# A change to a kernel

A Trainium2 kernel in raw Bass. Each change is traced through the code before it is run; then its result is given, and at the end why.

## The inputs

From the reference program:

~~~python
kernel_name = 'mk_hybrid_d1_jaxref_r8_7be352'
~~~

The reference program's inputs, by name, type and shape:

~~~text
L0_attn_a_x: float32 [2, 512, 256]
L0_attn_a_qkv: float32 [256, 768]
L0_attn_a_o_proj: float32 [256, 256]
L0_attn_a_gamma: float32 [256]
L0_attn_a_beta: float32 [256]
L0_attn_b_D_param: float32 [256]
L0_attn_b_log_dt: float32 [256]
L0_attn_b_A_real_log: float32 [256, 8]
L0_attn_b_A_imag: float32 [256, 8]
L0_attn_b_C_re: float32 [256, 8]
L0_attn_b_C_im: float32 [256, 8]
L0_ffn_gate_w: float32 [256, 768]
L0_ffn_up_w: float32 [256, 768]
L0_ffn_down_w: float32 [768, 256]
L0_ffn_gate_scale: float32 [768]
L0_ffn_up_scale: float32 [768]
L0_ffn_down_scale: float32 [256]
~~~

## The kernel

This version passes the check below. Parts that the changes do not touch are left out, as marked.

~~~python
from contextlib import ExitStack
import numpy as np
import concourse.bass as bass
from concourse import mybir
F32 = mybir.dt.float32
F16 = mybir.dt.float16
BF16 = mybir.dt.bfloat16
U32 = mybir.dt.uint32
I32 = mybir.dt.int32
ALU = mybir.AluOpType
ACT = mybir.ActivationFunctionType
AX_X = mybir.AxisListType.X
P = 128
EPS = 1e-5
MASKED = -3.0e38
WARM_UP = 14
WARM_BETWEEN = 8
ROUND = 1.5 * 2.0**23
FP8_LARGEST = 464.0
LOG2E = float(np.float32(np.log2(np.e)))
LN2_HI = 0.693145751953125
LN2_LO = float(np.log(2.0) - LN2_HI)
TWO_PI = [6.28125, 0.0019340515136718750, float(2 * np.pi - 6.28125 - 0.0019340515136718750)]
PI_BELOW = float(np.nextafter(np.float32(np.pi), np.float32(0)))
def hybrid_layer(nc, x, qkv, o_proj, gamma, beta, d_param, log_dt, a_real_log, a_imag, c_re, c_im,
                 gate_w, up_w, down_w, gate_scale, up_scale, down_scale, out):
    B, S, H = x.shape
    KEY = qkv.shape[1] // 3
    I = gate_w.shape[1]
    N = a_imag.shape[1]
    T = S // P
    C = H // P
    M = I // P
    K = B * T
    HN = C * N
    assert KEY == H and C == 2 and T == 4 and B == 2 and H * 2 == 512
    ctx = ExitStack()
    with ctx:
        def sb(name, shape, dt=F32):
            return ctx.enter_context(nc.sbuf_tensor(name, shape, dt))
        def sem(name):
            return ctx.enter_context(nc.semaphore(name))
# ... lines 43 to 51 left out
        qkv_sb = sb("qkv_sb", [P, C, 3 * KEY])
        wo_sb = sb("wo_sb", [P, C, H])
        w_turned = sb("w_turned", [P, 3, C, H])
        wqk = sb("wqk", [P, C, H])
        wvo = sb("wvo", [P, C, H])
        xn_cols = sb("xn_cols", [P, B, C, S])
        g_cols = sb("g_cols", [P, B, C, S])
        v_rows = sb("v_rows", [P, B, T, H])
# ... lines 60 to 75 left out
        down_scale_all = sb("down_scale_all", [P, H])
        ident = sb("ident", [P, P])
        ident16 = sb("ident16", [P, P], BF16)
        ones = sb("ones", [P, P])
        ones16 = sb("ones16", [P, 2], BF16)
        mask = sb("mask", [P, P], BF16)
        neg_half = sb("neg_half", [P, K])
        pos_half = sb("pos_half", [P, M])
        param_rows = sb("param_rows", [4 * C, P])
        params = sb("params", [P, 4 * C])
        gammas, betas, log_dts, d_params = (params[:, C * n:C * n + C] for n in range(4))
        scale_rows = sb("scale_rows", [2 * M, P])
        scales = sb("scales", [P, 2 * M])
        gate_scales, up_scales = scales[:, 0:M], scales[:, M:2 * M]
        stats = sb("stats", [P, 4, K, 6])
        mean_var = sb("mean_var", [P, 4, K, 2])
        var_eps = sb("var_eps", [P, 5, K])
# ... lines 93 to 104 left out
        FUSED = 4
        fused = sb("fused", [P, FUSED, S])
        f_head = sb("f_head", [P, M, S], F16)
        f_tail = sb("f_tail", [P, M, S], F16)
        s4d_in = sb("s4d_in", [P, 4, HN])
        e_in = sb("e_in", [P, HN + C])
        s4d = sb("s4d", [P, 40, HN + C])
        two_k = sb("two_k", [P, HN + C], I32)
        taps = sb("taps", [P, 2, C])
        taps_all = sb("taps_all", [P, 2, H])
        x_lag = sb("x_lag", [P, T, H])
        psum = ctx.enter_context(nc.psum_tensor("psum", [P, 8, 512], F32))
        x_loaded = [sem(f"x_loaded{n}") for n in range(K // 2)]
        q_loaded, k_loaded, v_loaded, wo_loaded = sem("q_loaded"), sem("k_loaded"), sem("v_loaded"), sem("wo_loaded")
        params_loaded, scales_loaded = sem("params_loaded"), sem("scales_loaded")
        a_loaded, c_loaded = sem("a_loaded"), sem("c_loaded")
        angle_ready, omega_loaded = sem("angle_ready"), sem("omega_loaded")
        w_loaded = [sem("gate_loaded"), sem("up_loaded"), sem("down_loaded")]
        down_scale_loaded = sem("down_scale_loaded")
        taps_spread, taps_loaded, out_stored = sem("taps_spread"), sem("taps_loaded"), sem("out_stored")
        pool_step = sem("pool_step")
        ident_ready, consts_ready = sem("ident_ready"), sem("consts_ready")
        params_turned, params_ready = sem("params_turned"), sem("params_ready")
        scales_turned, scales_ready = sem("scales_turned"), sem("scales_ready")
        dve_step = sem("dve_step")
        stats_ready = [sem(f"stats_ready{n}") for n in range(4)]
        rstd_ready = [sem(f"rstd_ready{n}") for n in range(4)]
        shift_ready = [sem(f"shift_ready{n}") for n in range(4)]
        std_ready, z2_ready, mean_back = sem("std_ready"), sem("z2_ready"), sem("mean_back")
        z_ready, z_by_act, z_turned = sem("z_ready"), sem("z_by_act"), sem("z_turned")
        xn_by_act, xn_by_dve = sem("xn_by_act"), sem("xn_by_dve")
        w_turned_pe, w_turned_ready = sem("w_turned_pe"), sem("w_turned_ready")
        wqk_made, wvo_made, wqk_ready, wvo_ready = sem("wqk_made"), sem("wvo_made"), sem("wqk_ready"), sem("wvo_ready")
        g_made, g_by_act, g_by_dve = sem("g_made"), sem("g_by_act"), sem("g_by_dve")
        v_made, v_by_act, v_by_dve = sem("v_made"), sem("v_by_act"), sem("v_by_dve")
# ... lines 140 to 153 left out
        f_tail_by_pool, f_tail_by_dve = sem("f_tail_by_pool"), sem("f_tail_by_dve")
        down_made, down_read = sem("down_made"), sem("down_read")
        x2_ready, x3_ready, lag_ready, x4_by_pool, x4_by_dve = sem("x2_ready"), sem("x3_ready"), sem("lag_ready"), sem("x4_by_pool"), sem("x4_by_dve")
        tanh_in, tanh_out, trig_in, trig_out, magnitude_ready, taps_ready = sem("tanh_in"), sem("tanh_out"), sem("trig_in"), sem("trig_out"), sem("magnitude_ready"), sem("taps_ready")
        POOL_TAILS = [(1, 3, 4), (1, 2, 4), (1, 2, 4), (1, 3, 4)]
        DVE_TAILS = [tuple(m for m in range(M) if m not in tiles) for tiles in POOL_TAILS]
        BANK_WT, BANK_WQK, BANK_WVO, BANK_PARAMS, BANK_SCALES, BANK_NORMS = [4, 5, 3], 2, 3, 7, 4, 5
        BANK_Z = [[0, 1], [4, 5]]
        BANK_G = [[6, 7], [0, 1]]
        BANK_V = [[2, 3], [4, 5]]
        BANK_S, BANK_PT, BANK_O = [6, 7], [2, 3], [0, 1]
        raws = (gate_raw, up_raw, down_raw)
        I_ALL = slice(0, C * I)
        def flat(tensor):
            return tensor[:].rearrange("p c n -> p (c n)")
        lifted = (flat(x2)[:, I_ALL], flat(scaled_down)[:, I_ALL], flat(down_raw))
        BANK_H, BANK_GATE, BANK_UP, BANK_DOWN = [4, 5], [6, 2], [7, 3], [0, 1]
# ... lines 171 to 175 left out
        def _(sp):
            def load_x(n):
                sp.dma_start(x_in[:, 2 * n:2 * n + 2, :], x_tiles[:, 2 * n:2 * n + 2, :]).then_inc(x_loaded[n], 16)
            def load_chunks(to, array, loaded):
                sp.dma_start(to, array.rearrange("(c p) n -> p c n", p=P)).then_inc(loaded, 16)
            def load_rows(to, vectors, loaded):
                at = 0
                for vector in vectors:
                    n = vector.shape[0] // P
                    sp.dma_start(to[at:at + n, :], vector.rearrange("(m p) -> m p", p=P)).then_inc(loaded, 16)
                    at += n
            load_x(0)
            load_chunks(qkv_sb[:, :, 0:KEY], qkv[:, 0:KEY], q_loaded)
            load_x(1)
            load_chunks(qkv_sb[:, :, KEY:2 * KEY], qkv[:, KEY:2 * KEY], k_loaded)
            load_rows(param_rows, (gamma, beta, log_dt, d_param), params_loaded)
            load_chunks(qkv_sb[:, :, 2 * KEY:], qkv[:, 2 * KEY:], v_loaded)
            load_x(2)
            load_x(3)
            load_chunks(wo_sb[:], o_proj, wo_loaded)
            load_rows(scale_rows, (gate_scale, up_scale), scales_loaded)
            load_chunks(gate_raw[:], gate_w, w_loaded[0])
            load_chunks(up_raw[:], up_w, w_loaded[1])
            load_chunks(down_raw[:], down_w, w_loaded[2])
            sp.dma_start(down_scale_all[:], down_scale.partition_broadcast(P)).then_inc(down_scale_loaded, 16)
            def store(tiles):
                sp.dma_start(out_tiles[:, tiles, :], x4[:, tiles, :]).then_inc(out_stored, 16)
            for k in (0, 2):
                sp.wait_ge(x4_by_pool, k + 2)
                store(slice(k, k + 2))
            for t in (0, 2):
                sp.wait_ge(x4_by_pool, T + t // 2 + 1)
                sp.wait_ge(x4_by_dve, t // 2 + 1)
                store(slice(T + t, T + t + 2))
            sp.wait_ge(out_stored, 16 * (K // 2))
        @block.gpsimd
        def _(pool):
            count = [0]
            def step(ins):
                count[0] += 1
                ins.then_inc(pool_step, 1)
                pool.wait_ge(pool_step, count[0])
            step(pool.memset(ident[:], 0.0))
            pool.affine_select(out=ident[:], in_=ident[:], compare_op=ALU.not_equal, fill=1.0, base=0,
                               pattern=[[-1, P]], channel_multiplier=1).then_inc(ident_ready, 1)
            step(pool.memset(neg_half[:], -0.5))
            def load_s4d(n, array, loaded):
                pool.dma_start(s4d_in[:, n, :].rearrange("p (c n) -> p c n", c=C),
                               array.rearrange("(c p) n -> p c n", p=P)).then_inc(loaded, 16)
            def inverse_std(n, k, count=1, twice=False, negative_mean=False, with_std=False):
                pool.wait_ge(stats_ready[n], k + count)
# ... lines 227 to 242 left out
            def mark(ins):
                count[0] += 1
                ins.then_inc(pool_step, 1)
            def settle():
                pool.wait_ge(pool_step, count[0])
            at = lambda n: s4d[:, n, 0:HN]
            omega, cr, ci, decay = s4d_in[:, 1, :], s4d_in[:, 2, :], s4d_in[:, 3, :], at(7)
            def product(n, left, right, op=ALU.mult):
                mark(pool.tensor_tensor(at(n), left, right, op))
            def taps_begin():
# ... lines 253 to 293 left out
            def taps_end():
                parts = [s4d[:, n, 0:HN].rearrange("p (c n) -> p c n", c=C) for n in (33, 37)]
                width = N
                while width > 1:
                    width //= 2
                    for part in parts:
                        mark(pool.tensor_tensor(part[:, :, 0:width], part[:, :, 0:width], part[:, :, width:2 * width], ALU.add))
                    settle()
                mark(pool.tensor_scalar(s4d[:, 38, 0:C], parts[0][:, :, 0], 2.0, 1.0, ALU.mult, ALU.mult))
                settle()
                pool.tensor_tensor(taps[:, 0, :], s4d[:, 38, 0:C], d_params, ALU.add)
                pool.tensor_scalar(taps[:, 1, :], parts[1][:, :, 0], 2.0, 1.0, ALU.mult, ALU.mult).then_inc(taps_ready, 1)
            def constants():
                load_s4d(2, c_re, c_loaded)
                load_s4d(3, c_im, c_loaded)
                pool.memset(pos_half[:], 0.5)
                pool.memset(ones16[:], 1.0)
                pool.memset(ones[:], 1.0)
                step(pool.memset(mask[:], 0.0))
                pool.affine_select(out=mask[:], in_=mask[:], compare_op=ALU.is_ge, fill=MASKED, base=0,
                                   pattern=[[-1, P]], channel_multiplier=1)
                pool.tensor_copy(ident16[:], ident[:]).then_inc(consts_ready, 1)
            def x_plus_scales():
                step(pool.tensor_scalar(var_eps[:, 4, :], mean_var[:, 0, :, 1], EPS, 1.0, ALU.add, ALU.mult))
                step(pool.tensor_tensor(rstd[:, 4, :], var_eps[:, 4, :], neg_half[:], ALU.pow))
                pool.tensor_scalar(one_rstd[:], rstd[:, 4, :], 1.0, 1.0, ALU.add, ALU.mult)
                step(pool.tensor_tensor(mean_rstd[:, 0, :], mean_var[:, 0, :, 0], rstd[:, 4, :], ALU.mult))
                pool.tensor_scalar(neg_x_plus[:], mean_rstd[:, 0, :], -1.0, 1.0, ALU.mult,
                                   ALU.mult).then_inc(x_plus_scales_ready, 1)
            pieces = [slice(S * n, S * n + S) for n in range(C * I // S)]
            def round_weight(w, rounded, ready):
                pool.wait_ge(grid_ready, w + 1)
                for part in pieces:
                    mark(pool.tensor_tensor(lifted[w][:, part], flat(raws[w])[:, part], grid[w][:, part], ALU.add))
                settle()
                for part in pieces:
                    last = pool.tensor_tensor(flat(rounded)[:, part], lifted[w][:, part], grid[w][:, part], ALU.subtract)
                last.then_inc(ready, 1)
            def angle_squares():
                pool.wait_ge(trig_in, 1)
                mark(pool.tensor_tensor(at(27), decay, decay, ALU.mult))
                mark(pool.tensor_tensor(at(28), omega, omega, ALU.mult))
                pool.wait_ge(trig_out, 1)
                pool.tensor_scalar(at(15), at(10), -1.0, 1.0, ALU.mult, ALU.add)
                mark(pool.tensor_scalar(at(14), at(10), 2.0, 1.0, ALU.mult, ALU.mult))
                settle()
                pool.tensor_tensor(at(28), at(27), at(28), ALU.add).then_inc(angle_ready, 1)
# ... lines 341 to 363 left out
            def tail(n, m):
                pool.wait_ge(f_head_ready, M * n + m + 1)
                pool.tensor_tensor(f_tail[:, m, :], fused[:, m % FUSED, :], f_head[:, m, :],
                                   ALU.subtract).then_inc(f_tail_by_pool, 1)
            def residual(n, new, old, tiles, ready):
                for k in tiles:
                    pool.wait_ge(down_read, K * n + k + 1)
                    pool.tensor_tensor(new[:, k, :], scaled_down[:, k, :], old[:, k, :], ALU.add).then_inc(ready, 1)
            def lag_tap(t):
                pool.wait_ge(taps_loaded, 1)
                pool.wait_ge(z2_ready, t + 1)
                pool.tensor_tensor(x_lag[:, t, :], normed[:, t, :], taps_all[:, 1, :], ALU.mult).then_inc(lag_ready, 1)
# ... lines 376 to 398 left out
        @block.scalar
        def _(act):
            def turned(w):
                act.wait_ge(w_turned_pe, w + 1)
                act.activation(w_turned[:, w, :, :].rearrange("p c n -> p (c n)"), psum[:, BANK_WT[w], :],
                               ACT.Copy).then_inc(w_turned_ready, 1)
            def xn_chunk(b):
                act.wait_ge(params_ready, 1)
                act.wait_ge(z_turned, C * b + 1)
                act.activation(xn_cols[:, b, 0, :], psum[:, BANK_Z[b][0], :], ACT.Identity, scale=gammas[:, 0:1],
                               bias=betas[:, 0:1]).then_inc(xn_by_act, 1)
            def g_part(b):
                act.wait_ge(g_made, C * b + 1)
                act.activation(g_cols[:, b, 0, :], psum[:, BANK_G[b][0], :], ACT.Copy,
                               scale=float(KEY) ** -0.5).then_inc(g_by_act, 1)
            def v_part(b):
                act.wait_ge(v_made, 2 * b + 1)
                act.activation(v_rows[:, b, 0:2, :].rearrange("p t n -> p (t n)"), psum[:, BANK_V[b][0], :],
                               ACT.Copy).then_inc(v_by_act, 1)
            act.dma_start(e_in[:, 0:HN].rearrange("p (c n) -> p c n", c=C),
                          a_real_log.rearrange("(c p) n -> p c n", p=P)).then_inc(a_loaded, 16)
            with nc.allow_non_contiguous_dma(reason="256 time steps, one per partition"):
                act.dma_start(e_in[:, HN:HN + C], log_dt.rearrange("(c p) -> p c", p=P)).then_inc(a_loaded, 16)
            act.dma_start(s4d_in[:, 1, :].rearrange("p (c n) -> p c n", c=C),
                          a_imag.rearrange("(c p) n -> p c n", p=P)).then_inc(omega_loaded, 16)
            turned(0)
            turned(1)
            act.wait_ge(tanh_in, 1)
            act.activation(s4d[:, 3, :], s4d[:, 2, :], ACT.Tanh, scale=0.5).then_inc(tanh_out, 1)
            act.wait_ge(wqk_made, 1)
            act.activation(wqk[:].rearrange("p c n -> p (c n)"), psum[:, BANK_WQK, :], ACT.Copy).then_inc(wqk_ready, 1)
            xn_chunk(0)
            turned(2)
            for k in range(T, K):
                act.wait_ge(shift_ready[0], k - T + 1)
                act.activation(normed[:, k, :], x_in[:, k, :], ACT.Identity, scale=rstd[:, 0, k:k + 1],
                               bias=neg_mean_rstd[:, 0, k:k + 1]).then_inc(z_by_act, 1)
            g_part(0)
            act.wait_ge(wvo_made, 1)
            act.activation(wvo[:].rearrange("p c n -> p (c n)"), psum[:, BANK_WVO, :], ACT.Copy).then_inc(wvo_ready, 1)
            xn_chunk(1)
            act.wait_ge(trig_in, 1)
            act.activation(s4d[:, 10, 0:HN], s4d[:, 8, 0:HN], ACT.Tanh, scale=0.5)
            act.activation(s4d[:, 11, 0:HN], s4d[:, 9, 0:HN], ACT.Sin)
            act.activation(s4d[:, 12, 0:HN], s4d[:, 9, 0:HN], ACT.Sin, scale=0.5).then_inc(trig_out, 1)
            v_part(0)
            act.wait_ge(scales_turned, 1)
            act.activation(scales[:], psum[:, BANK_SCALES, 0:2 * M], ACT.Copy).then_inc(scales_ready, 1)
            def square_weights(w):
                act.wait_ge(w_loaded[w], 16)
                act.activation(square[w][:], flat(raws[w]), ACT.Square).then_inc(squares_ready, 1)
            def add_norm(k):
                act.wait_ge(x_plus_scales_ready, 1)
                act.activation(x_plus[:, k, :], x_in[:, k, :], ACT.Identity, scale=one_rstd[:, k:k + 1],
                               bias=neg_x_plus[:, k:k + 1]).then_inc(x_plus_ready, 1)
            def normalise(n, k, source):
                t = k % T
                act.wait_ge(shift_ready[n], k + 1)
                act.activation(h_rows[:, k % T, :], source[:, k, :], ACT.Identity, scale=rstd[:, n, k:k + 1],
                               bias=neg_mean_rstd[:, n, k:k + 1]).then_inc(h_ready[t // 2], 1)
            def exp_scores(k):
                W = P * (k % T + 1)
                act.wait_ge(max_ready, k + 1)
                if k >= 2:
                    act.wait_ge(probs_turned, k - 1)
                act.activation(probs[:, k % 2, 0:W], psum[:, BANK_S[k % 2], 0:W], ACT.Exp,
                               bias=neg_max[:, k:k + 1], accum_out=row_sum[:, k:k + 1]).then_inc(probs_ready, 1)
            def copy_probs(k):
                W = P * (k % T + 1)
                act.wait_ge(probs_turned, k + 1)
                if k >= 2:
                    act.wait_ge(attn_made, k - 1)
                act.activation(probs_cols[:, k % 2, 0:W], psum[:, BANK_PT[k % 2], 0:W],
                               ACT.Copy).then_inc(probs_cols_ready, 1)
            def copy_h(n):
                for c in range(C):
                    act.wait_ge(h_turned, C * n + c + 1)
                    act.activation(h_head[:, c, :], psum[:, BANK_H[c], :], ACT.Copy).then_inc(h_head_ready, 1)
            square_weights(0)
            exp_scores(0)
# ... lines 479 to 496 left out
            def gate(n, m):
                act.wait_ge(gate_made, M * n + m + 1)
                act.activation(gated[:, m % 2, :], psum[:, BANK_GATE[m % 2], :], ACT.Silu,
                               scale=gate_scales[:, m:m + 1]).then_inc(gated_ready, 1)
            def head(n, m):
                act.wait_ge(fused_ready, M * n + m + 1)
                act.activation(f_head[:, m, :], fused[:, m % FUSED, :], ACT.Copy).then_inc(f_head_ready, 1)
            def copy_taps():
                act.wait_ge(taps_spread, 1)
                act.activation(taps_all[:].rearrange("p k h -> p (k h)"), psum[:, BANK_DOWN[1], :],
                               ACT.Copy).then_inc(taps_loaded, 1)
            def z_rows(k):
                act.wait_ge(shift_ready[2], k + 1)
                act.activation(normed[:, k, :], x2[:, k, :], ACT.Identity, scale=rstd[:, 2, k:k + 1],
                               bias=neg_mean_rstd[:, 2, k:k + 1]).then_inc(z2_ready, 1)
            def put_mean_back(k):
                act.activation(x3[:, k, :], x3[:, k, :], ACT.Identity, scale=1.0,
                               bias=mean_var[:, 2, k, 0:1]).then_inc(mean_back, 1)
            for n in range(2 * B):
# ... lines 516 to 555 left out
                head(n, 5)
        @block.vector
        def _(dve):
            count = [0]
            def step(ins):
                count[0] += 1
                ins.then_inc(dve_step, 1)
                dve.wait_ge(dve_step, count[0])
            def mark(ins):
                count[0] += 1
                ins.then_inc(dve_step, 1)
            def settle():
                dve.wait_ge(dve_step, count[0])
            def tile_stats(n, tiles, source):
                for k in tiles:
                    mark(dve.bn_stats(stats[:, n, k, :], source[:, k, :]))
                settle()
                for k in tiles:
                    dve.bn_aggr(mean_var[:, n, k, :], stats[:, n, k, :]).then_inc(stats_ready[n], 1)
            def normalise(tiles):
                for k in tiles:
                    dve.wait_ge(rstd_ready[0], k + 1)
                    dve.tensor_scalar(normed[:, k, :], x_in[:, k, :], mean_var[:, 0, k, 0:1], rstd[:, 0, k:k + 1],
                                      ALU.subtract, ALU.mult).then_inc(z_ready, 1)
            def first_stats(k):
                dve.wait_ge(x_loaded[k // 2], 16)
                tile_stats(0, [k, k + 1], x_in)
            def xn_chunk(b):
                dve.wait_ge(params_ready, 1)
                dve.wait_ge(z_turned, C * b + 2)
                dve.tensor_scalar(xn_cols[:, b, 1, :], psum[:, BANK_Z[b][1], :], gammas[:, 1:2], betas[:, 1:2],
                                  ALU.mult, ALU.add).then_inc(xn_by_dve, 1)
            def g_chunk(b):
                dve.wait_ge(g_made, C * b + 2)
                dve.tensor_scalar(g_cols[:, b, 1, :], psum[:, BANK_G[b][1], :], float(KEY) ** -0.5, None,
                                  ALU.mult).then_inc(g_by_dve, 1)
            def v_half(b):
                dve.wait_ge(v_made, 2 * b + 2)
                dve.tensor_copy(v_rows[:, b, 2:4, :].rearrange("p t n -> p (t n)"),
                                psum[:, BANK_V[b][1], :]).then_inc(v_by_dve, 1)
            W2 = HN + C
            st = lambda n, w=HN: s4d[:, n, 0:w]
            def exp_reduce():
                dve.wait_ge(a_loaded, 32)
                step(dve.tensor_scalar(st(0, W2), e_in[:], LOG2E, ROUND, ALU.mult, ALU.add))
                step(dve.tensor_scalar(st(0, W2), st(0, W2), -ROUND, None, ALU.add))
                step(dve.scalar_tensor_tensor(out=st(1, W2), in0=st(0, W2), scalar=-LN2_HI, in1=e_in[:], op0=ALU.mult, op1=ALU.add))
                step(dve.scalar_tensor_tensor(out=st(2, W2), in0=st(0, W2), scalar=-LN2_LO, in1=st(1, W2), op0=ALU.mult, op1=ALU.add))
                step(dve.tensor_scalar(st(4, W2), st(0, W2), -127.0, 128.0, ALU.max, ALU.min))
                dve.tensor_scalar(two_k[:], st(4, W2), 127.0, 2.0**23, ALU.add, ALU.mult).then_inc(tanh_in, 1)
            def exp_finish():
                dve.wait_ge(tanh_in, 1)
                dve.wait_ge(tanh_out, 1)
                step(dve.tensor_scalar(st(4, W2), st(3, W2), -1.0, 1.0, ALU.mult, ALU.add))
                step(dve.reciprocal(st(5, W2), st(4, W2)))
                step(dve.scalar_tensor_tensor(out=st(6, W2), in0=st(3, W2), scalar=1.0, in1=st(5, W2), op0=ALU.add, op1=ALU.mult))
                step(dve.tensor_tensor(st(7, W2), st(6, W2), two_k[:].bitcast(F32), ALU.mult))
            def exp_times_dt():
                dve.wait_ge(omega_loaded, 16)
                for c in range(C):
                    dt = s4d[:, 7, HN + c:HN + c + 1]
                    cs = slice(N * c, N * c + N)
                    dve.tensor_scalar(s4d[:, 8, cs], s4d[:, 7, cs], dt, -1.0, ALU.mult, ALU.mult)
                    mark(dve.tensor_scalar(s4d[:, 13, cs], s4d_in[:, 1, cs], dt, None, ALU.mult))
                settle()
            def reduce_angle():
                step(dve.tensor_scalar(st(14), st(13), 1.0 / (2.0 * np.pi), ROUND, ALU.mult, ALU.add))
                step(dve.tensor_scalar(st(14), st(14), -ROUND, None, ALU.add))
                for part in TWO_PI:
                    step(dve.scalar_tensor_tensor(out=st(13), in0=st(14), scalar=-part, in1=st(13), op0=ALU.mult, op1=ALU.add))
                dve.tensor_scalar(st(9), st(13), -PI_BELOW, PI_BELOW, ALU.max, ALU.min).then_inc(trig_in, 1)
            def magnitude():
                dve.wait_ge(angle_ready, 1)
                dve.reciprocal(st(16), st(15))
                dve.reciprocal(st(29), st(28)).then_inc(magnitude_ready, 1)
            def weight_grid(w):
                dve.wait_ge(w_loaded[w], 16)
                step(dve.tensor_scalar(grid[w][:].bitcast(U32), flat(raws[w]).bitcast(U32), 0x7F800000, None, ALU.bitwise_and))
                dve.tensor_scalar(grid[w][:], grid[w][:], 2.0**-6, 1.5 * 2.0**20, ALU.max, ALU.mult).then_inc(grid_ready, 1)
            halves = [slice(M * H // 2 * n, M * H // 2 * (n + 1)) for n in range(2)]
            def lift_down():
                dve.wait_ge(grid_ready, 3)
                for part in halves:
                    mark(dve.tensor_tensor(flat(down_raw)[:, part], flat(down_raw)[:, part], grid[2][:, part], ALU.add))
            def lower_down():
                settle()
                for part in halves:
                    last = dve.tensor_tensor(flat(down_q)[:, part], flat(down_raw)[:, part], grid[2][:, part], ALU.subtract)
                last.then_inc(down_rounded, 1)
            def largest_weight(w):
                rounded = (gate16, up16, down_q)[w]
                mark(dve.tensor_reduce(largest[:, w:w + 1], flat(rounded), AX_X, ALU.max, apply_absolute_value=True))
            def mark_beyond():
                settle()
                step(dve.tensor_reduce(largest[:, 3:4], largest[:, 0:3], AX_X, ALU.max))
                dve.tensor_scalar(beyond[:, 0:1], largest[:, 3:4], FP8_LARGEST, None, ALU.is_gt).then_inc(beyond_ready, 1)
# ... lines 652 to 659 left out
            def read_norms():
                dve.wait_ge(norms_made, 1)
                mark(dve.tensor_scalar(bound[:, 0, :], psum[:, BANK_NORMS, 0:M], 2.26, 5e-4, ALU.mult, ALU.add))
                dve.tensor_scalar(bound[:, 1, :], psum[:, BANK_NORMS, M:2 * M], 2.26, 5e-4, ALU.mult,
                                  ALU.add).then_inc(norms_read, 1)
# ... lines 665 to 674 left out
            def fit_powers():
                dve.wait_ge(bound_ready, 1)
                step(dve.tensor_scalar(bound[:, 5, :].bitcast(U32), bound[:, 4, :].bitcast(U32), 0x7F800000, None, ALU.bitwise_and))
                step(dve.tensor_scalar(bound[:, 6, :], bound[:, 5, :], 2.0**-80, 2.0**-14, ALU.max, ALU.mult))
                step(dve.reciprocal(bound[:, 7, :], bound[:, 6, :]))
                dve.tensor_tensor(up_scales_fit[:], up_scales, bound[:, 7, :], ALU.mult).then_inc(fit_ready, 1)
            def h_tails(n):
                for c in range(C):
                    dve.wait_ge(h_head_ready, C * n + c + 1)
                    dve.tensor_tensor(h_tail[:, c, :], psum[:, BANK_H[c], :], h_head[:, c, :],
                                      ALU.subtract).then_inc(h_tail_ready, 1)
            def row_max(k):
                dve.wait_ge(scores_made, k + 1)
                dve.tensor_reduce(neg_max[:, k:k + 1], psum[:, BANK_S[k % 2], 0:P * (k % T + 1)], AX_X, ALU.max,
                                  negate=True).then_inc(max_ready, 1)
            def attention_out(k):
# ... lines 691 to 693 left out
                dve.wait_ge(x_plus_ready, k + 1)
                dve.scalar_tensor_tensor(out=x1[:, k, :], in0=psum[:, BANK_O[k % 2], 0:H], scalar=inv_sum[:, k:k + 1],
                                         in1=x_plus[:, k, :], op0=ALU.mult, op1=ALU.add).then_inc(x1_ready, 1)
                dve.wait_ge(x1_ready, k + 1)
                tile_stats(1, [k], x1)
            first_stats(0)
            normalise((0, 1))
            first_stats(2)
            exp_reduce()
            normalise((2, 3))
            dve.wait_ge(params_turned, 1)
            dve.tensor_copy(params[:], psum[:, BANK_PARAMS, 0:4 * C]).then_inc(params_ready, 1)
            exp_finish()
            xn_chunk(0)
            first_stats(T)
            first_stats(T + 2)
            exp_times_dt()
            reduce_angle()
            weight_grid(0)
            g_chunk(0)
            weight_grid(1)
            xn_chunk(1)
            weight_grid(2)
            lift_down()
            row_max(0)
            v_half(0)
            lower_down()
            g_chunk(1)
# ... lines 722 to 738 left out
            def ffn_scale(j):
                k, t = j % K, j % T
                dve.wait_ge(down_made, j // 2 + 1)
                dve.tensor_tensor(scaled_down[:, k, :], psum[:, BANK_DOWN[t // 2], H * (t % 2):H * (t % 2) + H],
                                  down_scale_all[:], ALU.mult).then_inc(down_read, 1)
            def x2_stats(tiles):
                dve.wait_ge(x2_ready, tiles[-1] + 1)
                tile_stats(2, tiles, x2)
            def x3_stats(tiles):
                dve.wait_ge(x3_ready, tiles[-1] + 1)
                tile_stats(3, tiles, x3)
# ... lines 750 to 775 left out
            def tail(n, m):
                dve.wait_ge(f_head_ready, M * n + m + 1)
                dve.tensor_tensor(f_tail[:, m, :], fused[:, m % FUSED, :], f_head[:, m, :],
                                  ALU.subtract).then_inc(f_tail_by_dve, 1)
            for n in range(2 * B):
# ... lines 781 to 807 left out
                for m in range(M):
                    if n == 0 or m > 0:
                        fuse(n, m)
                    if n == 3 and m == 1:
                        tail(n, 0)
                    if m in DVE_TAILS[n] and (n == 0 or m > 0):
                        tail(n, m)
                    if n == 0 and m == 1:
                        dve.wait_ge(gate_up_ready, 2)
                        largest_weight(1)
                    if n == 0 and m == 3:
                        dve.wait_ge(down_rounded, 1)
                        largest_weight(2)
                if n == 0:
                    mark_beyond()
            def add_x3(t):
                k = T + t
                dve.wait_ge(down_read, K + k + 1)
                dve.scalar_tensor_tensor(out=x4[:, k, :], in0=scaled_down[:, k, :], scalar=mean_var[:, 2, k, 0:1],
                                         in1=x3[:, k, :], op0=ALU.add, op1=ALU.add).then_inc(x4_by_dve, 1)
# ... lines 828 to 832 left out
        def _(pe):
            def column(bank, start, width):
                return psum[:, bank, start:start + width]
            pe.wait_ge(ident_ready, 1)
            def warm_up(times):
                for n in range(times):
                    pe.transpose(column(BANK_NORMS, 0, P), ident[:], ident[:])
            warm_up(WARM_UP)
            def turn_w(w, loaded):
                pe.wait_ge(loaded, 16)
                for kc in range(C):
                    for c in range(C):
                        last = pe.transpose(column(BANK_WT[w], kc * H + c * P, P),
                                            qkv_sb[:, c, w * KEY + kc * P:w * KEY + kc * P + P], ident[:])
                last.then_inc(w_turned_pe, 1)
            def fold(bank, left, right):
                for c in range(C):
                    for kc in range(C):
                        last = pe.matmul(column(bank, c * H, H), w_turned[:, left, kc, c * P:c * P + P], right(kc),
                                         start=(kc == 0), stop=(kc == C - 1))
                return last
            def turn_z(b, tiles=range(T)):
                for t in tiles:
                    pe.wait_ge(z_by_act if b else z_ready, t + 1)
                    for c in range(C):
                        turned = pe.transpose(column(BANK_Z[b][c], t * P, P), normed[:, T * b + t, c * P:c * P + P], ident[:])
                        if t == T - 1:
                            turned.then_inc(z_turned, 1)
            def make_g(b):
                pe.wait_ge(xn_by_act, b + 1)
                pe.wait_ge(xn_by_dve, b + 1)
                for j in range(C):
                    for c in range(C):
                        last = pe.matmul(column(BANK_G[b][j], 0, S), wqk[:, c, j * P:j * P + P], xn_cols[:, b, c, :],
                                         start=(c == 0), stop=(c == C - 1))
                    last.then_inc(g_made, 1)
            def make_v(b):
                for t in range(T):
                    for c in range(C):
                        last = pe.matmul(column(BANK_V[b][t // 2], H * (t % 2), H), xn_cols[:, b, c, t * P:t * P + P],
                                         wvo[:, c, :], start=(c == 0), stop=(c == C - 1))
                    if t % 2:
                        last.then_inc(v_made, 1)
            turn_w(0, q_loaded)
            warm_up(WARM_BETWEEN)
            turn_w(1, k_loaded)
            pe.wait_ge(params_loaded, 64)
            pe.transpose(column(BANK_PARAMS, 0, 4 * C), param_rows[:], ident[0:4 * C, 0:4 * C]).then_inc(params_turned, 1)
            turn_z(0, (0, 1))
            pe.wait_ge(w_turned_ready, 2)
            fold(BANK_WQK, 0, lambda kc: w_turned[:, 1, kc, :]).then_inc(wqk_made, 1)
            turn_z(0, (2, 3))
            turn_w(2, v_loaded)
            pe.wait_ge(wqk_ready, 1)
            pe.wait_ge(params_ready, 1)
            make_g(0)
            pe.wait_ge(w_turned_ready, 3)
            pe.wait_ge(wo_loaded, 16)
            fold(BANK_WVO, 2, lambda kc: wo_sb[:, kc, :]).then_inc(wvo_made, 1)
            def scores(k):
                b, i = tile_of[k]
                if k == 0:
                    pe.wait_ge(consts_ready, 1)
                    pe.wait_ge(g_by_act, 1)
                    pe.wait_ge(g_by_dve, 1)
                if k == T:
                    pe.wait_ge(g_by_act, 2)
                    pe.wait_ge(g_by_dve, 2)
                if k >= 2:
                    pe.wait_ge(probs_ready, k - 1)
                W = P * (i + 1)
                for j in range(C):
                    pe.matmul(column(BANK_S[k % 2], 0, W), g_cols[:, b, j, i * P:i * P + P], xn_cols[:, b, j, 0:W],
                              start=(j == 0), stop=(j == C - 1))
                pe.matmul(column(BANK_S[k % 2], i * P, P), ident16[:], mask[:], start=False, stop=True,
                          skip_group_check=True).then_inc(scores_made, 1)
            def turn_probs(k):
                pe.wait_ge(probs_ready, k + 1)
                if k == 0:
                    pe.wait_ge(v_by_act, 1)
                    pe.wait_ge(v_by_dve, 1)
                if k >= 2:
                    pe.wait_ge(probs_cols_ready, k - 1)
                for t in range(k % T + 1):
                    last = pe.transpose(column(BANK_PT[k % 2], t * P, P), probs[:, k % 2, t * P:t * P + P], ident[:])
                last.then_inc(probs_turned, 1)
            def attend(k):
                b, i = tile_of[k]
# ... lines 921 to 926 left out
                for t in range(i + 1):
                    last = pe.matmul(column(BANK_O[k % 2], 0, H), probs_cols[:, k % 2, t * P:t * P + P],
                                     v_rows[:, b, t, :], start=(t == 0), stop=(t == i))
                last.then_inc(attn_made, 1)
            def channel_norms():
                pe.wait_ge(squares_ready, 2)
                pe.wait_ge(v_by_dve, 2)
                for w in range(2):
                    for m in range(M):
                        for c in range(C):
                            last = pe.matmul(column(BANK_NORMS, M * w + m, 1), square[w][:, c * I + m * P:c * I + m * P + P],
                                             ones16[:, 0:1], start=(c == 0), stop=(c == C - 1))
                last.then_inc(norms_made, 1)
            def turn_h(n, half, first=False):
                pe.wait_ge(h_ready[half], n * 2 + 2)
                if not first:
                    pe.wait_ge(h_tail_ready, n * C)
                for c in range(C):
                    for t in (2 * half, 2 * half + 1):
                        last = pe.transpose(column(BANK_H[c], t * P, P), h_rows[:, t, c * P:c * P + P], ident[:])
                    if half == 1:
                        last.then_inc(h_turned, 1)
            turn_z(1)
            pe.wait_ge(wvo_ready, 1)
            make_v(0)
            scores(0)
            pe.wait_ge(scales_loaded, 32)
            pe.wait_ge(xn_by_act, 2)
            pe.transpose(column(BANK_SCALES, 0, 2 * M), scale_rows[:], ident[0:2 * M, 0:2 * M]).then_inc(scales_turned, 1)
            make_g(1)
            scores(1)
            turn_probs(0)
            pe.wait_ge(scales_ready, 1)
            make_v(1)
            for k in range(2, K):
                scores(k)
# ... lines 963 to 973 left out
            def gate_up(n, m):
                for w, banks, made, read in ((gate16, BANK_GATE, gate_made, gated_ready), (up16, BANK_UP, up_made, fused_ready)):
                    if m >= 2:
                        pe.wait_ge(read, n * M + (m - 1))
                    for part, ready in ((h_head, h_head_ready), (h_tail, h_tail_ready)):
                        for c in range(C):
                            if m == 0 and w is gate16:
                                pe.wait_ge(ready, n * C + (c + 1))
                            last = pe.matmul(column(banks[m % 2], 0, S), w[:, c, m * P:m * P + P], part[:, c, :],
                                             start=(part is h_head and c == 0), stop=(part is h_tail and c == C - 1))
                    last.then_inc(made, 1)
            def down(n, m):
                if m in POOL_TAILS[n]:
# ... lines 987 to 992 left out
                for t in range(T):
# ... lines 994 to 997 left out
                    if m == M - 1 and t % 2:
                        last.then_inc(down_made, 1)
            def spread_taps():
                pe.wait_ge(taps_ready, 1)
                pe.wait_ge(x1_ready, K)
                for k in range(2):
                    for c in range(C):
                        last = pe.matmul(column(BANK_DOWN[1], k * H + c * P, P), taps[:, k, c:c + 1].to_broadcast([P, P]),
                                         ident[:], start=True, stop=True)
                last.then_inc(taps_spread, 1)
            LAG = 3
            def ffn_pass(n):
# ... lines 1010 to 1030 left out
_INS = ['x', 'qkv', 'o_proj', 'gamma', 'beta', 'd_param', 'log_dt', 'a_real_log', 'a_imag', 'c_re', 'c_im',
        'gate_w', 'up_w', 'down_w', 'gate_scale', 'up_scale', 'down_scale']
def kernel(L0_attn_a_x, L0_attn_a_qkv, L0_attn_a_o_proj, L0_attn_a_gamma, L0_attn_a_beta, L0_attn_b_D_param,
# ... lines 1034 to 1042 left out
    for name, value in zip(_INS, given):
        array = np.ascontiguousarray(value)
        arrays[f"in_{name}"] = array
        aps.append(nc.dram_tensor(f"in_{name}", array.shape, mybir.dt.from_np(array.dtype), kind="ExternalInput").ap())
    out = nc.dram_tensor("out", arrays["in_x"].shape, F32, kind="ExternalOutput").ap()
# ... lines 1048 to 1051 left out
~~~

## The check

Each version is built for the chip and then run in the instruction-level simulator with its race detector on. The run must end, and the outputs must be finite and agree with the reference within bounds. A version can fail by a data race, a semaphore race, a deadlock, NaN or inf, wrong values, a read of memory that it has not written, or a refusal by the build. The simulator fills memory that was never written with NaN and refuses most reads of bytes that still belong to an earlier tile.

## Change 1, to the kernel above

~~~diff
--- before.py
+++ after.py
@@ -14,7 +14,7 @@
 EPS = 1e-5
 MASKED = -3.0e38
 WARM_UP = 14
-WARM_BETWEEN = 8
+WARM_BETWEEN = 4
 ROUND = 1.5 * 2.0**23
 FP8_LARGEST = 464.0
 LOG2E = float(np.float32(np.log2(np.e)))
@@ -81,9 +81,8 @@
         mask = sb("mask", [P, P], BF16)
         neg_half = sb("neg_half", [P, K])
         pos_half = sb("pos_half", [P, M])
-        param_rows = sb("param_rows", [4 * C, P])
-        params = sb("params", [P, 4 * C])
-        gammas, betas, log_dts, d_params = (params[:, C * n:C * n + C] for n in range(4))
+        params = sb("params", [P, 3 * C])
+        gammas, betas, d_params = (params[:, C * n:C * n + C] for n in range(3))
         scale_rows = sb("scale_rows", [2 * M, P])
         scales = sb("scales", [P, 2 * M])
         gate_scales, up_scales = scales[:, 0:M], scales[:, M:2 * M]
@@ -117,6 +116,7 @@
         x_loaded = [sem(f"x_loaded{n}") for n in range(K // 2)]
         q_loaded, k_loaded, v_loaded, wo_loaded = sem("q_loaded"), sem("k_loaded"), sem("v_loaded"), sem("wo_loaded")
         params_loaded, scales_loaded = sem("params_loaded"), sem("scales_loaded")
+        d_loaded = sem("d_loaded")
         a_loaded, c_loaded = sem("a_loaded"), sem("c_loaded")
         angle_ready, omega_loaded = sem("angle_ready"), sem("omega_loaded")
         w_loaded = [sem("gate_loaded"), sem("up_loaded"), sem("down_loaded")]
@@ -124,7 +124,6 @@
         taps_spread, taps_loaded, out_stored = sem("taps_spread"), sem("taps_loaded"), sem("out_stored")
         pool_step = sem("pool_step")
         ident_ready, consts_ready = sem("ident_ready"), sem("consts_ready")
-        params_turned, params_ready = sem("params_turned"), sem("params_ready")
         scales_turned, scales_ready = sem("scales_turned"), sem("scales_ready")
         dve_step = sem("dve_step")
         stats_ready = [sem(f"stats_ready{n}") for n in range(4)]
@@ -157,7 +156,8 @@
         tanh_in, tanh_out, trig_in, trig_out, magnitude_ready, taps_ready = sem("tanh_in"), sem("tanh_out"), sem("trig_in"), sem("trig_out"), sem("magnitude_ready"), sem("taps_ready")
         POOL_TAILS = [(1, 3, 4), (1, 2, 4), (1, 2, 4), (1, 3, 4)]
         DVE_TAILS = [tuple(m for m in range(M) if m not in tiles) for tiles in POOL_TAILS]
-        BANK_WT, BANK_WQK, BANK_WVO, BANK_PARAMS, BANK_SCALES, BANK_NORMS = [4, 5, 3], 2, 3, 7, 4, 5
+        BANK_WT, BANK_WQK, BANK_WVO, BANK_SCALES, BANK_NORMS = [4, 5, 3], [2, 7], 3, 4, 5
+        HALVES_S = (slice(0, S // 2), slice(S // 2, S))
         BANK_Z = [[0, 1], [4, 5]]
         BANK_G = [[6, 7], [0, 1]]
         BANK_V = [[2, 3], [4, 5]]
@@ -186,9 +186,8 @@
                     at += n
             load_x(0)
             load_chunks(qkv_sb[:, :, 0:KEY], qkv[:, 0:KEY], q_loaded)
+            load_chunks(qkv_sb[:, :, KEY:2 * KEY], qkv[:, KEY:2 * KEY], k_loaded)
             load_x(1)
-            load_chunks(qkv_sb[:, :, KEY:2 * KEY], qkv[:, KEY:2 * KEY], k_loaded)
-            load_rows(param_rows, (gamma, beta, log_dt, d_param), params_loaded)
             load_chunks(qkv_sb[:, :, 2 * KEY:], qkv[:, 2 * KEY:], v_loaded)
             load_x(2)
             load_x(3)
@@ -301,6 +300,7 @@
                     settle()
                 mark(pool.tensor_scalar(s4d[:, 38, 0:C], parts[0][:, :, 0], 2.0, 1.0, ALU.mult, ALU.mult))
                 settle()
+                pool.wait_ge(d_loaded, 16)
                 pool.tensor_tensor(taps[:, 0, :], s4d[:, 38, 0:C], d_params, ALU.add)
                 pool.tensor_scalar(taps[:, 1, :], parts[1][:, :, 0], 2.0, 1.0, ALU.mult, ALU.mult).then_inc(taps_ready, 1)
             def constants():
@@ -402,11 +402,14 @@
                 act.wait_ge(w_turned_pe, w + 1)
                 act.activation(w_turned[:, w, :, :].rearrange("p c n -> p (c n)"), psum[:, BANK_WT[w], :],
                                ACT.Copy).then_inc(w_turned_ready, 1)
-            def xn_chunk(b):
-                act.wait_ge(params_ready, 1)
-                act.wait_ge(z_turned, C * b + 1)
-                act.activation(xn_cols[:, b, 0, :], psum[:, BANK_Z[b][0], :], ACT.Identity, scale=gammas[:, 0:1],
+            def xn_chunk(b, cols, made):
+                act.wait_ge(params_loaded, 32)
+                act.wait_ge(z_turned, C * (made - 1) + 1)
+                act.activation(xn_cols[:, b, 0, cols], psum[:, BANK_Z[b][0], cols], ACT.Identity, scale=gammas[:, 0:1],
                                bias=betas[:, 0:1]).then_inc(xn_by_act, 1)
+            def load_columns(to, vector, loaded):
+                with nc.allow_non_contiguous_dma(reason="256 values, one per partition"):
+                    act.dma_start(to, vector.rearrange("(c p) -> p c", p=P)).then_inc(loaded, 16)
             def g_part(b):
                 act.wait_ge(g_made, C * b + 1)
                 act.activation(g_cols[:, b, 0, :], psum[:, BANK_G[b][0], :], ACT.Copy,
@@ -417,26 +420,30 @@
                                ACT.Copy).then_inc(v_by_act, 1)
             act.dma_start(e_in[:, 0:HN].rearrange("p (c n) -> p c n", c=C),
                           a_real_log.rearrange("(c p) n -> p c n", p=P)).then_inc(a_loaded, 16)
-            with nc.allow_non_contiguous_dma(reason="256 time steps, one per partition"):
-                act.dma_start(e_in[:, HN:HN + C], log_dt.rearrange("(c p) -> p c", p=P)).then_inc(a_loaded, 16)
+            load_columns(e_in[:, HN:HN + C], log_dt, a_loaded)
+            load_columns(gammas, gamma, params_loaded)
+            load_columns(betas, beta, params_loaded)
             act.dma_start(s4d_in[:, 1, :].rearrange("p (c n) -> p c n", c=C),
                           a_imag.rearrange("(c p) n -> p c n", p=P)).then_inc(omega_loaded, 16)
+            load_columns(d_params, d_param, d_loaded)
             turned(0)
             turned(1)
+            xn_chunk(0, HALVES_S[0], 1)
+            for c in range(C):
+                act.wait_ge(wqk_made, c + 1)
+                act.activation(wqk[:, c, :], psum[:, BANK_WQK[c], 0:H], ACT.Copy).then_inc(wqk_ready, 1)
             act.wait_ge(tanh_in, 1)
             act.activation(s4d[:, 3, :], s4d[:, 2, :], ACT.Tanh, scale=0.5).then_inc(tanh_out, 1)
-            act.wait_ge(wqk_made, 1)
-            act.activation(wqk[:].rearrange("p c n -> p (c n)"), psum[:, BANK_WQK, :], ACT.Copy).then_inc(wqk_ready, 1)
-            xn_chunk(0)
+            xn_chunk(0, HALVES_S[1], 2)
             turned(2)
             for k in range(T, K):
                 act.wait_ge(shift_ready[0], k - T + 1)
                 act.activation(normed[:, k, :], x_in[:, k, :], ACT.Identity, scale=rstd[:, 0, k:k + 1],
                                bias=neg_mean_rstd[:, 0, k:k + 1]).then_inc(z_by_act, 1)
             g_part(0)
-            act.wait_ge(wvo_made, 1)
+            act.wait_ge(wvo_made, 2)
             act.activation(wvo[:].rearrange("p c n -> p (c n)"), psum[:, BANK_WVO, :], ACT.Copy).then_inc(wvo_ready, 1)
-            xn_chunk(1)
+            xn_chunk(1, slice(0, S), 3)
             act.wait_ge(trig_in, 1)
             act.activation(s4d[:, 10, 0:HN], s4d[:, 8, 0:HN], ACT.Tanh, scale=0.5)
             act.activation(s4d[:, 11, 0:HN], s4d[:, 9, 0:HN], ACT.Sin)
@@ -580,10 +587,10 @@
             def first_stats(k):
                 dve.wait_ge(x_loaded[k // 2], 16)
                 tile_stats(0, [k, k + 1], x_in)
-            def xn_chunk(b):
-                dve.wait_ge(params_ready, 1)
-                dve.wait_ge(z_turned, C * b + 2)
-                dve.tensor_scalar(xn_cols[:, b, 1, :], psum[:, BANK_Z[b][1], :], gammas[:, 1:2], betas[:, 1:2],
+            def xn_chunk(b, cols, made):
+                dve.wait_ge(params_loaded, 32)
+                dve.wait_ge(z_turned, C * made)
+                dve.tensor_scalar(xn_cols[:, b, 1, cols], psum[:, BANK_Z[b][1], cols], gammas[:, 1:2], betas[:, 1:2],
                                   ALU.mult, ALU.add).then_inc(xn_by_dve, 1)
             def g_chunk(b):
                 dve.wait_ge(g_made, C * b + 2)
@@ -699,12 +706,11 @@
             first_stats(0)
             normalise((0, 1))
             first_stats(2)
+            xn_chunk(0, HALVES_S[0], 1)
             exp_reduce()
             normalise((2, 3))
-            dve.wait_ge(params_turned, 1)
-            dve.tensor_copy(params[:], psum[:, BANK_PARAMS, 0:4 * C]).then_inc(params_ready, 1)
             exp_finish()
-            xn_chunk(0)
+            xn_chunk(0, HALVES_S[1], 2)
             first_stats(T)
             first_stats(T + 2)
             exp_times_dt()
@@ -712,7 +718,7 @@
             weight_grid(0)
             g_chunk(0)
             weight_grid(1)
-            xn_chunk(1)
+            xn_chunk(1, slice(0, S), 3)
             weight_grid(2)
             lift_down()
             row_max(0)
@@ -845,27 +851,30 @@
                         last = pe.transpose(column(BANK_WT[w], kc * H + c * P, P),
                                             qkv_sb[:, c, w * KEY + kc * P:w * KEY + kc * P + P], ident[:])
                 last.then_inc(w_turned_pe, 1)
-            def fold(bank, left, right):
+            def fold(places, left, right, made):
                 for c in range(C):
                     for kc in range(C):
-                        last = pe.matmul(column(bank, c * H, H), w_turned[:, left, kc, c * P:c * P + P], right(kc),
+                        last = pe.matmul(column(*places[c], H), w_turned[:, left, kc, c * P:c * P + P], right(kc),
                                          start=(kc == 0), stop=(kc == C - 1))
-                return last
+                    last.then_inc(made, 1)
             def turn_z(b, tiles=range(T)):
                 for t in tiles:
                     pe.wait_ge(z_by_act if b else z_ready, t + 1)
                     for c in range(C):
                         turned = pe.transpose(column(BANK_Z[b][c], t * P, P), normed[:, T * b + t, c * P:c * P + P], ident[:])
-                        if t == T - 1:
+                        if t == T - 1 or (b == 0 and t == 1):
                             turned.then_inc(z_turned, 1)
-            def make_g(b):
-                pe.wait_ge(xn_by_act, b + 1)
-                pe.wait_ge(xn_by_dve, b + 1)
-                for j in range(C):
-                    for c in range(C):
-                        last = pe.matmul(column(BANK_G[b][j], 0, S), wqk[:, c, j * P:j * P + P], xn_cols[:, b, c, :],
-                                         start=(c == 0), stop=(c == C - 1))
+            def make_g(b, j, at=0, width=S):
+                for c in range(C):
+                    if b == 0:
+                        pe.wait_ge(wqk_ready, c + 1)
+                    last = pe.matmul(column(BANK_G[b][j], at, width), wqk[:, c, j * P:j * P + P],
+                                     xn_cols[:, b, c, at:at + width], start=(c == 0), stop=(c == C - 1))
+                if at + width == S:
                     last.then_inc(g_made, 1)
+            def columns_there(made):
+                pe.wait_ge(xn_by_act, made)
+                pe.wait_ge(xn_by_dve, made)
             def make_v(b):
                 for t in range(T):
                     for c in range(C):
@@ -874,21 +883,22 @@
                     if t % 2:
                         last.then_inc(v_made, 1)
             turn_w(0, q_loaded)
+            turn_w(1, k_loaded)
             warm_up(WARM_BETWEEN)
-            turn_w(1, k_loaded)
-            pe.wait_ge(params_loaded, 64)
-            pe.transpose(column(BANK_PARAMS, 0, 4 * C), param_rows[:], ident[0:4 * C, 0:4 * C]).then_inc(params_turned, 1)
             turn_z(0, (0, 1))
             pe.wait_ge(w_turned_ready, 2)
-            fold(BANK_WQK, 0, lambda kc: w_turned[:, 1, kc, :]).then_inc(wqk_made, 1)
+            fold([(bank, 0) for bank in BANK_WQK], 0, lambda kc: w_turned[:, 1, kc, :], wqk_made)
+            turn_w(2, v_loaded)
+            columns_there(1)
+            make_g(0, 0, 0, S // 2)
             turn_z(0, (2, 3))
-            turn_w(2, v_loaded)
-            pe.wait_ge(wqk_ready, 1)
-            pe.wait_ge(params_ready, 1)
-            make_g(0)
+            make_g(0, 1, 0, S // 2)
+            columns_there(2)
+            make_g(0, 0, S // 2, S // 2)
+            make_g(0, 1, S // 2, S // 2)
             pe.wait_ge(w_turned_ready, 3)
             pe.wait_ge(wo_loaded, 16)
-            fold(BANK_WVO, 2, lambda kc: wo_sb[:, kc, :]).then_inc(wvo_made, 1)
+            fold([(BANK_WVO, c * H) for c in range(C)], 2, lambda kc: wo_sb[:, kc, :], wvo_made)
             def scores(k):
                 b, i = tile_of[k]
                 if k == 0:
@@ -951,9 +961,11 @@
             make_v(0)
             scores(0)
             pe.wait_ge(scales_loaded, 32)
-            pe.wait_ge(xn_by_act, 2)
+            pe.wait_ge(xn_by_act, 3)
             pe.transpose(column(BANK_SCALES, 0, 2 * M), scale_rows[:], ident[0:2 * M, 0:2 * M]).then_inc(scales_turned, 1)
-            make_g(1)
+            columns_there(3)
+            make_g(1, 0)
+            make_g(1, 1)
             scores(1)
             turn_probs(0)
             pe.wait_ge(scales_ready, 1)
~~~

### Trace

1. The diff, hunk by hunk.
 - `WARM_BETWEEN` goes from 8 to 4.
 - `param_rows` goes; `params` is `[P, 3 * C]`, split into `gammas`, `betas`, `d_params`.
 - New semaphore `d_loaded`; `params_turned` and `params_ready` are removed.
 - Banks: `BANK_PARAMS` (7) goes, `BANK_WQK` becomes `[2, 7]`, and `BANK_WT` `[4, 5, 3]`, `BANK_WVO` 3, `BANK_SCALES` 4, `BANK_NORMS` 5 stay. `HALVES_S` is new.
 - SP queue: the K weights load before `load_x(1)`; the parameter row loads are gone.
 - Pool: `taps_end` waits for `d_loaded` at 16.
 - ACT: `xn_chunk` takes a column range and a count; `load_columns` loads `log_dt`, `gamma`, `beta`, `d_param`; `wqk` is copied in two pieces; `tanh` moves later.
 - DVE: `xn_chunk` likewise; the `params` copy goes; the first half runs before `exp_reduce`.
 - PE: `fold` takes places and a semaphore; `turn_z` also increments at t=1 of b=0; `make_g` works by j and column range; `turn_w(1, k_loaded)` now comes before `warm_up(WARM_BETWEEN)`; folds, `turn_w(2)`, `turn_z` and `make_g` are reordered; later `make_g(1)` is split and the wait is 3.

2. Parameter loads. `load_columns(gammas, gamma, params_loaded)` and the one for `betas` each add 16, and both readers wait for 32, which is the full sum. `d_param` adds 16 to `d_loaded`, matched by `pool.wait_ge(d_loaded, 16)` directly before `d_params` is read. `log_dt` with `a_real_log` still gives 32 on `a_loaded`. The destinations are `[P, 2]` slices of SBUF written under the names that are read. Does any left-out line still name `log_dts` or `params_ready`? The printed lines do not show one, and `log_dt` reaches the computation through `e_in`.

3. `z_turned` counts. b=0, t=1: two increments, total 2. b=0, t=3: total 4. b=1, t=3: total 6. ACT waits `C * (made - 1) + 1` = 1, 3, 5; DVE waits `C * made` = 2, 4, 6. The increments come from PE, whose matmuls complete in program order, so the first of each pair is chunk 0. These match.

4. Half-column chunks. For b=0 the first half reads banks 0 and 1, columns 0 to 255. `turn_z(0, (2, 3))` writes columns 256 to 511 of the same banks. Can that collide with the readers? PE first runs `columns_there(1)`, which waits for `xn_by_act` 1 and `xn_by_dve` 1, after both reads. No overlap remains. The second half is guarded by `columns_there(2)`, and the whole of b=1 by `columns_there(3)`.

5. `wqk` path. `fold` writes bank 2 columns 0:256 for c=0 and bank 7 for c=1, with `wqk_made` 1 and 2. ACT waits `c + 1`, copies each, and raises `wqk_ready` to 1 and 2. `make_g(0, 0, 0, 256)` waits for 1 and then 2 before `make_g(0, 1, ...)` writes bank 7, so ACT's read of bank 7 is finished. The halves of banks 6 and 7 are separate groups that finish one before the other begins: the second `start` clears bits, not the data already there. `g_made` is incremented only when `at + width == S`, giving 1 and 2, then 3 and 4 for b=1. `wvo_made` reaches 2 and ACT waits 2.

6. Cyclic waits. PE's `turn_z(0, (0, 1))` needs `z_ready` 2 from DVE's `normalise((0, 1))`, which precedes the new DVE `xn_chunk`. ACT's `xn_chunk(0, HALVES_S[0], 1)` follows `turned(1)`, fed by PE before it. PE's `columns_there(1)` needs only those. PE's `turn_z(0, (2, 3))` needs `normalise((2, 3))`, after `exp_reduce`, which waits only for loads. ACT's `tanh_in` is given by `exp_reduce`; ACT's second half needs `z_turned` 3, produced after `make_g(0, 0, 0, 256)`, whose `wqk_ready` ACT gave earlier. `turned(2)` follows. No cycle shows.

7. Warm-up order. The new PE sequence is `turn_w(0, q_loaded)`, `turn_w(1, k_loaded)`, `warm_up(WARM_BETWEEN)`, `turn_z(0, (0, 1))`. `turn_w(1)` writes `column(BANK_WT[w], kc * H + c * P, P)` with `BANK_WT[1]` = 5: bank 5, starts 0, 128, 256, 384. Its last transpose raises `w_turned_pe` to 2. `warm_up` runs `pe.transpose(column(BANK_NORMS, 0, P), ident[:], ident[:])` four times, with `BANK_NORMS` = 5: bank 5, columns 0 to 127, all partitions. Is there a wait between the two? `warm_up` contains none, and none is printed between the calls.

8. The reader of bank 5. ACT's `turned(1)` does `act.wait_ge(w_turned_pe, 2)` and reads `psum[:, BANK_WT[1], :]`, all 512 columns. Nothing makes the warm-up transposes wait for this read: the first PE wait on its completion is `pe.wait_ge(w_turned_ready, 2)`, after `turn_z(0, (0, 1))`, hence after the warm-up. The wait for `z_ready` comes later too and concerns DVE. So four PE writes and one ACT read of bank 5 are unordered. In the old order `warm_up` stood before `turn_w(1)`, when bank 5 held nothing to be read; its result was simply overwritten by PE itself in order.

9. Consequence. The Trainium skill's PSUM page states that a TensorE write and a ScalarE read on the same bank and quadrant at once raise a collision, with no arbitration in hardware. The values suffer as well: columns 0 to 127 hold the kc=0, c=0 block of the transposed K weights, and the warm-up replaces it with the identity. PE issues it directly behind `turn_w(1)`, while ACT only then begins, possibly still in `turned(0)`. `wqk` would then be wrong, but the race stands on any timing, since no semaphore orders the pair.

10. Remaining places. The first `warm_up(WARM_UP)` also writes bank 5 but precedes `turn_w(1)` on PE. `turn_w(2)` writes bank 3, freed from `BANK_PARAMS` worries, and `fold` into bank 3 waits for `w_turned_ready` 3. `pe.wait_ge(xn_by_act, 3)` before the scales transpose into bank 4 follows ACT's read of bank 4 for b=1. These close.

11. Weighing. The only fault found is the warm-up into bank 5 between `turn_w(1)` and ACT's copy. It lies very early in the run and is present on every schedule, so a race report is expected ahead of the wrong values it would also cause. The forecast is a data race in PSUM.

Verdict before the run: it fails with a data race (chance of passing: 3 in 100).

### Result

The version failed with a data race.

~~~text
PsumBankConflict: PSUM bank conflict (core 0): Activation READ(psum) and the earlier PE WRITE(psum) both use PSUM bank 5, partitions 0-31, and nothing orders them: the earlier instruction is PE instruction #26 and engine Activation is only synchronized with PE instructions through #22.
Prior Instruction I-1169 :  PE Matmult out=[dt.float32@psum_set+2560:[[4096, 128], [1, 128]]] in=[dt.float32@ident_set:[[128, 128], [1, 128]], dt.float32@ident_set:[[128, 128], [1, 128]]] start_tensor_calc=True stop_tensor_calc=True is_transpose=True tile_size=(128, 128) tile_position=(0, 0) 
Current Instruction I-380 : ACT Activation wait:S[w_turned_pe]>=2 out=[dt.float32@w_turned_set+512:[[1536, 128], [1, 512]]] in=[dt.float32@psum_set+2560:[[4096, 128], [1, 512]], 0, 1, 0] func=ActivationFunctionType.Copy  update:S[w_turned_ready]++1
~~~

## Trying a fix

Steps 7 and 8 found it. PE instruction #26 is the last of 14 + 4 + 4 + 4 transposes, so the fourth warm-up; Activation waits w_turned_pe>=2, hence through #22, the end of turn_w(1). A repair needs a bank without a pending reader: bank 6 keeps the new order.

~~~diff
--- before.py
+++ after.py
@@ -841,7 +841,7 @@
                 return psum[:, bank, start:start + width]
             pe.wait_ge(ident_ready, 1)
-            def warm_up(times):
+            def warm_up(times, bank=BANK_NORMS):
                 for n in range(times):
-                    pe.transpose(column(BANK_NORMS, 0, P), ident[:], ident[:])
+                    pe.transpose(column(bank, 0, P), ident[:], ident[:])
             warm_up(WARM_UP)
             def turn_w(w, loaded):
@@ -885,5 +885,5 @@
             turn_w(0, q_loaded)
             turn_w(1, k_loaded)
-            warm_up(WARM_BETWEEN)
+            warm_up(WARM_BETWEEN, BANK_G[0][0])
             turn_z(0, (0, 1))
             pe.wait_ge(w_turned_ready, 2)
~~~

Bank 6 has no earlier user, and its next writer is PE's own make_g(0, 0, 0, S // 2), which starts a fresh group. ACT first reads it in g_part(0), after g_made. Bank 5 then stays untouched from turn_w(1) until turn_z(1), behind w_turned_ready 2. The patch adds no wait, count or space. What remains is a second fault hidden by this early stop, in the half-column groups or a left-out line; the printed waits there appear to close. Chance of passing: 90 in 100.

The patched version passed the check.

The run confirms that `warm_up(WARM_BETWEEN, BANK_G[0][0])` removes the reported conflict and shows no second fault; the patched version was not run on a chip. The patch cures the fault by separating the banks, adds no wait, and gives up nothing of the change: the warm-up stays behind `turn_w(1, k_loaded)`. That nothing left out uses bank 6 before `make_g` rests on the printed lines and this run. The printed code shows no other place to mend.

## Why change 1 failed

The rule comes from the message: a PE write and an ACT read of one PSUM bank on the same group of 32 partitions need an order between them. Before the change, the second warm-up stood ahead of `turn_w(1, k_loaded)` on PE, so ACT's wait for `w_turned_pe` covered it too. On a chip, harm is open whenever the accesses meet or the identity lands before ACT's read (not run).

The trace in hindsight. The forecast before the run was right, and for the real cause: steps 7 and 8 decided it. One remark in step 10 is false: it ties bank 3 to `BANK_PARAMS`, which was bank 7, as step 1 says; the verdict does not rest on it. Step 9's "`wqk` would then be wrong" depends on timing: the identity must land before ACT's read, or the two accesses must collide. No run showed a wrong `wqk`. Step 5 recounts correctly: `wqk_made` 2, `g_made` 2 then 4, `wvo_made` 2. The patched version keeps the half-column order, the `wqk` pieces and the `z_turned` counts, so the doubts of steps 3 to 6 are settled as far as this check goes. Step 2's question about `log_dts` and `params_ready` in left-out lines closes likewise, since that version builds and passes.

To carry over. When PE work, dummy work included, is moved past a semaphore increment, check whether that increment or an earlier one has let another engine use its PSUM bank on the same partitions. If so, the work needs an order against that engine's access, for example by PE first waiting for it to finish, or a place that no other engine may still be using, such as another bank.
